# A change to a kernel

A Trainium2 kernel in raw Bass. Each change is traced through the code before it is run; then its result is given, and at the end why.

## The inputs

From the reference program:

~~~python
kernel_name = 'mk_dlrm_tower_d1_rec_r8_147a77'
~~~

The reference program's inputs, by name, type and shape:

~~~text
dense_ctx: float32 [512, 16]
ids: int32 [512, 16]
tbl_0: float32 [1250, 256]
tbl_1: float32 [1250, 256]
tbl_2: float32 [12500, 256]
tbl_3: float32 [1000, 256]
tbl_4: float32 [12500, 256]
tbl_5: float32 [1250, 256]
tbl_6: float32 [12500, 256]
tbl_7: float32 [1000, 256]
tbl_8: float32 [1250, 256]
tbl_9: float32 [1250, 256]
tbl_10: float32 [1250, 256]
tbl_11: float32 [12500, 256]
tbl_12: float32 [12500, 256]
tbl_13: float32 [1250, 256]
tbl_14: float32 [12500, 256]
tbl_15: float32 [12500, 256]
W_top1: float32 [64, 512]
b_top1: float32 [512]
W_top2: float32 [512, 256]
b_top2: float32 [256]
W_top3: float32 [256, 1]
L0_rec_Ws: float32 [3, 16, 256]
L0_rec_bs: float32 [3, 16]
~~~

## The kernel

This version passes the check below. Lines that stand in the diff are not repeated here, as marked.

~~~python
from contextlib import ExitStack
import numpy as np
import concourse.bass as bass
from concourse import mybir
F32 = mybir.dt.float32
# ... lines 6 to 11 stand in the diff
NT = 4
UB = NT * GB
NU = B // UB
NV = 4
EH = 64
NC = E // EH
NQ = 2
HB = UB // NQ
HC = P
CB = 2
SB = NQ * CB
NJ = 4
TR = P // NJ
PAIRS = F * (F - 1) // 2
# ... lines 26 to 31 stand in the diff
KROWS = ROWS + F
VOCAB = [1250, 1250, 12500, 1000, 12500, 1250, 12500, 1000, 1250, 1250, 1250, 12500, 12500, 1250,
# ... lines 34 to 56 stand in the diff
def psum_done(piece):
    _, phase, c = piece
# ... lines 59 to 75 stand in the diff
    with ctx:
        def sb(name, shape, dt=F32):
            return ctx.enter_context(nc.sbuf_tensor(name, shape, dt))
        def pb(name, shape):
            return ctx.enter_context(nc.psum_tensor(name, shape, F32))
        def sem(name):
            return ctx.enter_context(nc.semaphore(name))
        ids_sb = sb("ids_sb", [P, B // GB], I32)
        vocab_sb = sb("vocab_sb", [P, 3])
        idf = sb("idf", [P, B // GB])
        idw = sb("idw", [P, B // GB])
        idx = sb("idx", [P, B // GB], I32)
        X = sb("X", [P, NV, NT, E])
        XT = sb("XT", [P, NV, NQ, NC, HC])
        PR = sb("PR", [P, 2, NQ, NC, GB, COLS])
# ... lines 91 to 98 stand in the diff
        sel_sb = sb("sel_sb", [P, 2 * NJ, TR])
        w0_sb = sb("w0_sb", [P, NC, TR])
        w1l_sb = sb("w1l_sb", [P, NC, TR])
        w2l_sb = sb("w2l_sb", [P, NC, TR])
        b0row_sb = sb("b0row_sb", [1, TR])
        minus_half = sb("minus_half", [1, CB * F])
        bias_sb = sb("bias_sb", [P, 3])
        floor_sb = sb("floor_sb", [P, 3])
        lifted_sb = sb("lifted_sb", [P, 3])
        bias2 = sb("bias2", [P, 1])
        w1_sb = sb("w1_sb", [KROWS, H1])
        b1_sb = sb("b1_sb", [P, HC1])
        w2_sb = sb("w2_sb", [P, HC1, H2])
        b2_sb = sb("b2_sb", [P, HC2])
        w3_sb = sb("w3_sb", [P, HC2])
        H = sb("H", [KROWS, B])
        h1 = sb("h1", [P, HC1, B])
        h2 = sb("h2", [P, HC2, B])
        y_sb = sb("y_sb", [1, B])
        T = pb("T", [P, 2, NQ, NC, HC])
        Y = pb("Y", [P, 2, 512])
# ... lines 120 to 125 stand in the diff
        ident_in = sem("ident_in")
        bias_in = sem("bias_in")
        spread_in = sem("spread_in")
        consts_in = sem("consts_in")
        weights_in = sem("weights_in")
        dense_in = sem("dense_in")
        index_ready = sem("index_ready")
        dve_step = sem("dve_step")
        bias2_ready = sem("bias2_ready")
        minus_half_ready = sem("minus_half_ready")
        gathered = [[sem(f"gathered{v}{q}") for q in range(NQ)] for v in range(NV)]
        transposed = sem("transposed")
        xt_ready = sem("xt_ready")
        squared = sem("squared")
        dve_products = sem("dve_products")
        pool_products = sem("pool_products")
        u_ready = sem("u_ready")
        u_read = sem("u_read")
        y_ready = sem("y_ready")
        z0_ready = sem("z0_ready")
        mask_ready = sem("mask_ready")
        zx_ready = sem("zx_ready")
        zb_ready = sem("zb_ready")
# ... lines 149 to 157 stand in the diff
                eng.wait_ge(s, value)
        def halves_filled(n):
            return NQ * (n + 1)
        def dve_done(n, h=NQ - 1):
# ... lines 162 to 205 stand in the diff
            k, phase, c = piece
            if phase in (SELECT, OUTPUT):
                return H[0:ROWS, samples(k)] if phase == SELECT else y_sb[:, samples(k)]
            return (h1 if phase == HIDDEN1 else h2)[:, c, samples(k)]
        def piece_bias(piece):
            _, phase, c = piece
            return (b1_sb if phase == HIDDEN1 else b2_sb)[:, c:c + 1]
        block = ctx.enter_context(nc.Block())
        @block.sync
        def _(sp):
            sp.dma_start(ids_sb[:], ids).then_inc(ids_in, 16)
            sp.dma_start(ident_sb[:], ident).then_inc(ident_in, 16)
            sp.dma_start(bias_sb[:], bias).then_inc(bias_in, 16)
            for tile, src in ((w1l_sb, w1l), (w2l_sb, w2l), (w0_sb, w0), (mask_g_sb, mask_g),
                              (b0row_sb, b0row)):
                sp.dma_start(tile[:], src).then_inc(consts_in, 16)
            sp.wait_ge(xt_ready, 1)
            sp.dma_start(spread_sb[:], spread).then_inc(spread_in, 16)
            sp.wait_ge(xt_ready, 2 * NQ)
            for tile, src in ((sel_sb, sel), (w1_sb, w1), (b1_sb, b1), (w2_sb, w2), (b2_sb, b2),
# ... lines 226 to 232 stand in the diff
        def multiply(eng, pr, x0, x1, rect):
            h, f0, f1 = rect
            first = FIRST_PAIR[h]
            pr = pr[:, :, first:first + F // 2 * h].rearrange("q n (k f g) -> q n k f g", f=h, g=h)
            if (f0, f1) == (0, h):
                pr = pr.rearrange("q n k f g -> q n k (f g)")
            else:
                pr = pr[:, :, 0, f0:f1, :]
            x0 = x0.rearrange("q (n f x) -> q n f x", f=2 * h, x=1)[:, :, f0:f1, :]
            x1 = x1.rearrange("q (n x g) -> q n x g", g=2 * h, x=1)[:, :, :, h:2 * h]
            shape = [P, x0.shape[1], f1 - f0, h]
            return eng.tensor_tensor(pr, x0.broadcast_to(shape), x1.broadcast_to(shape), ALU.mult)
        def views(n, qs):
            if len(qs) == NQ:
                return (PR[:, n % 2, :, :, :, :].rearrange("q h c b s -> q (h c b) s"),
                        T[:, n % 2, :, :, :].rearrange("q h c n -> q (h c n)"),
                        XT[:, n % NV, :, :, :].rearrange("q h c n -> q (h c n)"))
            h = qs[0]
            return (PR[:, n % 2, h, :, :, :].rearrange("q c b s -> q (c b) s"),
                    T[:, n % 2, h, :, :].rearrange("q c n -> q (c n)"),
                    XT[:, n % NV, h, :, :].rearrange("q c n -> q (c n)"))
        @block.gpsimd
        def _(pool):
            def gather(n):
                wait(pool, transposed, halves_filled(n - NV))
                for g in range(NT):
                    pool.indirect_dma_start(
                        out=X[:, n % NV, g, :], out_offset=None, in_=table,
                        in_offset=bass.IndirectOffsetOnAxis(
                            ap=idx[:, NT * n + g:NT * n + g + 1], axis=0),
                    ).then_inc(gathered[n % NV][g // 2], 16)
            pool.wait_ge(index_ready, 1)
            gather(0)
            pool.wait_ge(index_ready, 2)
            gather(1)
            gather(2)
            for n in range(1, NU):
                wait(pool, y_ready, 2 * (n - 1))
                for qs in ([[0], [1]] if n == NU - 1 else [[0, 1]]):
                    pool.wait_ge(xt_ready, NQ * n + qs[-1] + 1)
                    pr, _, x = views(n, qs)
# ... lines 274 to 279 stand in the diff
                act.wait_ge(transposed, NQ * n + qs[-1] + 1)
                wait(act, dve_products, dve_done(n - NV))
                wait(act, pool_products, pool_done(n - NV))
                wait(act, u_ready, n - NV + 1)
                _, t, x = views(n, qs)
                act.activation(x, t, ACT.Copy).then_inc(xt_ready, len(qs))
            def square(n):
                wait(act, y_ready, 2 * (n - 1))
                act.wait_ge(xt_ready, halves_filled(n))
                pr, _, x = views(n, (0, 1))
                act.activation(pr[:, :, PAIRS:COLS], x.rearrange("q (n f) -> q n f", f=F), ACT.Square,
                               scale=ROOT_HALF).then_inc(squared, 1)
            def read_u(n):
                act.wait_ge(u_ready, n + 1)
                at = n * P
                act.activation(U[:, at:at + 3 * P].rearrange("q (k w) -> q k w", k=2)[:, :, 0:SB * F],
                               YD[:, 0:P].rearrange("q (k w) -> q k w", k=2), ACT.Copy)\
                    .then_inc(u_read, 1)
            def sum_y(n, h):
                act.wait_ge(y_ready, 2 * n + h + 1)
                for b in range(CB):
                    y = Y[:, h, b * COLS:(b + 1) * COLS]
                    k = CB * h + b
# ... lines 303 to 315 stand in the diff
                act.wait_ge(mlp_psum[k], psum_done(bank_done(piece)))
                if phase in (SELECT, OUTPUT):
                    ins = act.activation(piece_sbuf(piece), piece_psum(piece), ACT.Copy)
                else:
                    ins = act.activation(piece_sbuf(piece), piece_psum(piece), ACT.Relu,
                                         bias=piece_bias(piece))
                ins.then_inc(mlp_sbuf[k], 1)
            act.dma_start(vocab_sb[:], vocab).then_inc(vocab_in, 16)
            fill(0, (0,))
# ... lines 325 to 336 stand in the diff
                if n >= 1:
                    sum_y(n - 1, 0)
# ... lines 339 to 371 stand in the diff
            def link(ins):
                chain[0] += 1
                ins.then_inc(dve_step, 1)
                dve.wait_ge(dve_step, chain[0])
            dve.wait_ge(ids_in, 16)
            dve.wait_ge(vocab_in, 16)
            for cols in (slice(0, NT), slice(NT, B // GB)):
                link(dve.tensor_scalar(idw[:, cols], ids_sb[:, cols], 0.0, vocab_sb[:, 0:1], ALU.is_lt,
                                       ALU.mult))
                link(dve.scalar_tensor_tensor(out=idf[:, cols], in0=idw[:, cols],
                                              scalar=vocab_sb[:, 1:2], in1=ids_sb[:, cols],
                                              op0=ALU.add, op1=ALU.add))
                dve.tensor_scalar(idx[:, cols], idf[:, cols], vocab_sb[:, 1:2], vocab_sb[:, 2:3],
                                  ALU.max, ALU.min).then_inc(index_ready, 1)
            dve.memset(minus_half[:], -0.5).then_inc(minus_half_ready, 1)
            link(dve.memset(zz[:, 0, SB:2 * SB], 0.0))
            dve.wait_ge(bias_in, 16)
            dve.tensor_scalar(bias2[:], bias_sb[:, 0:1], 2.0, None, ALU.mult)\
# ... lines 390 to 433 stand in the diff
            for n in range(NU):
                wait(dve, y_ready, 2 * (n - 1))
                left = [(8, pool_rows(n), 8)] if pool_rows(n) < 8 else []
                if n == 0:
                    for q in range(NQ):
                        dve.wait_ge(xt_ready, q + 1)
                        for rect in [(4, 0, 4)] + left + [(2, 0, 2), (1, 0, 1)]:
                            last = products(n, [q], rect)
                    last.then_inc(dve_products, 1)
                elif n < NU - 1:
                    dve.wait_ge(xt_ready, halves_filled(n))
                    for rect in left:
                        products(n, [0, 1], rect)
# ... lines 447 to 492 stand in the diff
                wait(pe, xt_ready, halves_filled(n - 2))
                wait(pe, dve_products, dve_done(n - 2))
                for h in range(NQ):
                    pe.wait_ge(gathered[n % NV][h], 32 * (n // NV + 1))
                    for c in range(NC):
                        last = pe.transpose(
                            T[:, n % 2, h, c, :],
                            X[:, n % NV, 2 * h:2 * h + 2, :].rearrange("q g (e c) -> q c (g e)", c=NC)
                            [:, c, :], ident_sb[:])
                    last.then_inc(transposed, 1)
# ... lines 503 to 509 stand in the diff
                    wait_sbuf(pe, done)
                for piece in MLP_STEPS.get(n, []):
                    tower(piece)
                for l, w in enumerate((w1l_sb, w2l_sb)):
                    for c in range(NC):
                        for j in range(NJ):
                            last = pe.matmul(
                                YD[TR * j:TR * j + TR, SB * F * l:SB * F * (l + 1)], w[:, c, :],
                                XT[:, n % NV, :, c, CB * F * j:CB * F * (j + 1)],
                                start=c == 0, stop=c == NC - 1)
                last.then_inc(u_ready, 1)
            def contract(n, h):
                pe.wait_ge(dve_products, dve_done(n, h))
                wait(pe, pool_products, pool_done(n, h))
                pe.wait_ge(squared, n + 1)
                wait(pe, z0_ready, 2 * (n - 1) + h + 1)
                for c in range(NC):
                    for j in range(NJ):
                        pe.matmul(
                            Y[TR * j:TR * j + TR, h, 0:YC], w0_sb[:, c, :],
                            PR[:, n % 2, h, c, CB * j:CB * (j + 1), :].rearrange("q b s -> q (b s)"),
                            start=c == 0, stop=False)
                for j in range(NJ):
                    out_d = Y[TR * j:TR * j + TR, h, 0:YC].rearrange("q (b s) -> q b s", b=CB)
                    last = pe.matmul(out_d[:, :, PAIRS:COLS], b0row_sb[:],
# ... lines 535 to 560 stand in the diff
                        last = pe.matmul(to[:, :, 4 * h + j, :], sel_sb[:, 2 * j + h, :],
                                         src.rearrange("q n (d b) -> q n d b", b=CB),
                                         start=True, stop=True)
                return last
            def tower(piece):
                k, phase, c = piece
                to = piece_psum(piece)
# ... lines 568 to 574 stand in the diff
                elif phase == HIDDEN2:
                    for q in range(HC1):
                        wait_sbuf(pe, (k, HIDDEN1, q))
                        last = pe.matmul(to, w2_sb[:, q, c * P:(c + 1) * P], h1[:, q, cols],
                                         start=q == 0, stop=q == HC1 - 1)
                else:
                    for q in range(HC2):
                        wait_sbuf(pe, (k, HIDDEN2, q))
                        last = pe.matmul(to, w3_sb[:, q:q + 1], h2[:, q, cols], start=q == 0,
                                         stop=q == HC2 - 1)
                last.then_inc(mlp_psum[k], 1)
            pe.wait_ge(ident_in, 16)
            transpose(0)
            pe.wait_ge(consts_in, 16 * 5)
            pe.wait_ge(minus_half_ready, 1)
            transpose(1)
            for n in range(NU):
                if n >= 1:
                    contract(n - 1, 0)
                if n == 1:
                    pe.matmul(mask_g_ps, ident_sb[:], mask_g_sb[:], start=True, stop=True)\
                        .then_inc(mask_ready, 1)
                if n == 2:
                    pe.wait_ge(spread_in, 16)
                if n >= 2:
                    spread_rows(n - 2)
                if n >= 1:
# ... lines 602 to 634 stand in the diff
    p = np.arange(P)
    first = np.concatenate([[0], np.cumsum(VOCAB)[:-1]])
    vocab = np.stack([np.tile(v, GB) for v in (np.array(VOCAB), first, first + np.array(VOCAB) - 1)],
                     axis=1).astype(f32)
    def stationary(l):
        w = np.zeros((2, EH, NC, 2, F), f32)
        for h in range(2):
            w[h, :, :, h, :] = a["L0_rec_Ws"][l].T.reshape(EH, NC, F)
        return w.reshape(P, NC, TR)
    group = p // F
    sel = np.zeros((P, 2 * NJ, TR), f32)
    sel[p, group, p % F] = 1
    bs = a["L0_rec_bs"]
    w1 = np.zeros((KROWS, H1), f32)
    for l in range(3):
        w1[TR * l:TR * l + F] = a["W_top1"][F * l:F * l + F]
    w1[ROWS:] = a["W_top1"][3 * F:]
    return {
        "table": np.concatenate([a[f"tbl_{f}"] for f in range(F)], axis=0),
        "ids": a["ids"].reshape(B // GB, P).T, "vocab": vocab,
        "ident": np.eye(P, dtype=f32),
        "mask_g": (p[:, None] % F == np.arange(F)).astype(f32),
        "spread": (group[:, None] == group[None, :]).astype(f32),
        "sel": sel,
        "w0": stationary(0), "w1l": stationary(1), "w2l": stationary(2),
        "b0row": np.tile(bs[0], 2)[None, :],
        "bias": np.stack([np.tile(b, P // F) for b in bs], axis=1),
        "w1": w1, "b1": a["b_top1"].reshape(H1 // P, P).T,
        "w2": a["W_top2"].reshape(H1 // P, P, H2).transpose(1, 0, 2),
        "b2": a["b_top2"].reshape(H2 // P, P).T,
        "w3": a["W_top3"].reshape(H2 // P, P).T,
        "dense": a["dense_ctx"].T,
    }
def kernel(**inputs):
    import concourse.bacc as bacc
    from concourse.bass_utils import run_bass_kernel_spmd
    nc = bacc.Bacc("TRN2", target_bir_lowering=False, num_devices=1)
    arrays, args = {}, {}
    for name, v in layout(inputs).items():
        v = np.ascontiguousarray(v)
        arrays[f"in_{name}"] = v
        args[name] = nc.dram_tensor(f"in_{name}", v.shape, mybir.dt.from_np(v.dtype),
                                    kind="ExternalInput").ap()
    out = nc.dram_tensor("out_0", (1, B), F32, kind="ExternalOutput").ap()
    build(nc, out=out, **args)
    r = run_bass_kernel_spmd(nc, [arrays], core_ids=[0])
    return r.results[0]["out_0"].reshape(B, 1)
~~~

## The check

Each version is built for the chip and then run in the instruction-level simulator with its race detector on. The run must end, and the outputs must be finite and agree with the reference within bounds. A version can fail by a data race, a semaphore race, a deadlock, NaN or inf, wrong values, a read of memory that it has not written, or a refusal by the build. The simulator fills memory that was never written with NaN and refuses most reads of bytes that still belong to an earlier tile.

## Change 1, to the kernel above

~~~diff
--- before.py
+++ after.py
@@ -6,6 +6,7 @@
 I32 = mybir.dt.int32
 ACT = mybir.ActivationFunctionType
 ALU = mybir.AluOpType
+AX = mybir.AxisListType
 B, F, E = 512, 16, 256
 P = 128
 GB = P // F
@@ -26,6 +27,7 @@
 COLS = PAIRS + F
 YC = CB * COLS
 NS = NU + 1
+NPR = 3
 H1, H2 = 512, 256
 HC1, HC2 = H1 // P, H2 // P
 ROWS = 96
@@ -34,23 +36,30 @@
          12500, 12500]
 FIRST_PAIR = {8: 0, 4: 64, 2: 96, 1: 112}
 ROOT_HALF = float(np.sqrt(np.float32(0.5)))
-POOL_ROWS = {0: 0, NU - 2: 6, NU - 1: 6}
-TAIL_SHARE = {(NU - 2, 0): 2, (NU - 1, 0): 2, (NU, 1): 2}
-CU = 4
-CW = CU * UB
+POOL_ROWS = {0: 0, NU - 2: 6, NU - 1: 7}
+STAGES = [(s, l) for s in range(NU + 1) for l in range(2) if 0 <= s - l < NU]
+SPREADS = [tuple(h for h in STAGES if h[0] == s) for s in range(NU - 1)] + [(h,) for h in STAGES[-3:]]
+FOLDS = [((NU - 3, 1), (0, SB)), ((NU - 2, 1), (0, SB)), ((NU - 1, 1), (2, SB))]
+DVE_SUMS = [(NU - 1, 0), (NU, 1)]
+ACT_SUMS = [h for h in STAGES if (h, (0, SB)) not in FOLDS and h != (NU - 4, 1)]
+ACT_SUMS.insert(ACT_SUMS.index((NU - 3, 0)) + 1, (NU - 4, 1))
+DVE_BLOCKS = 2
+CHUNKS = [(0, 3), (3, 3), (6, 3), (9, 4), (13, 3)]
+LAST = len(CHUNKS) - 1
 SELECT, HIDDEN1, HIDDEN2, OUTPUT = range(4)
 FIRST_PIECE = (0, 1, 1 + HC1, 1 + HC1 + HC2)
-DVE_PIECES = [(2, HIDDEN1, 0), (2, HIDDEN1, 1), (3, HIDDEN1, 1), (3, HIDDEN1, 3), (3, HIDDEN2, 1)]
+DVE_PIECES = [(3, HIDDEN2, 0), (3, HIDDEN2, 1), (LAST, HIDDEN1, 1), (LAST, HIDDEN1, 3), (LAST, HIDDEN2, 1)]
+def layer_pieces(k, phase):
+    return [(k, phase, c) for c in range((1, HC1, HC2, 1)[phase])]
 MLP_STEPS = {
-    7: [(0, SELECT, 0)],
-    8: [(0, HIDDEN1, 0), (0, HIDDEN1, 1), (0, HIDDEN1, 2)],
-    9: [(0, HIDDEN1, 3)],
-    10: [(0, HIDDEN2, 0)],
-    11: [(0, HIDDEN2, 1), (1, SELECT, 0)],
-    12: [(1, HIDDEN1, 0), (1, HIDDEN1, 1), (1, HIDDEN1, 2)],
-    13: [(1, HIDDEN1, 3), (0, OUTPUT, 0)],
-    14: [(1, HIDDEN2, 0)],
-    15: [(1, HIDDEN2, 1), (2, SELECT, 0)],
+    6: layer_pieces(0, SELECT),
+    7: layer_pieces(0, HIDDEN1),
+    8: layer_pieces(0, HIDDEN2),
+    9: layer_pieces(0, OUTPUT) + layer_pieces(1, SELECT),
+    10: layer_pieces(1, HIDDEN1),
+    11: layer_pieces(1, HIDDEN2),
+    12: layer_pieces(1, OUTPUT) + layer_pieces(2, SELECT),
+    13: layer_pieces(2, HIDDEN1),
 }
 def pool_rows(n):
     return POOL_ROWS.get(n, 4)
@@ -59,17 +68,8 @@
     return FIRST_PIECE[phase] + c + 1
 def sbuf_done(piece):
     k, phase, c = piece
-    of = [(k, p, q) for p, n in enumerate((1, HC1, HC2, 1)) for q in range(n)]
+    of = sum((layer_pieces(k, p) for p in range(4)), [])
     return sum((q in DVE_PIECES) == (piece in DVE_PIECES) for q in of[:of.index(piece) + 1])
-def halves_of(s):
-    return [l for l in range(2) if 0 <= s - l < NU]
-def halves_before(s):
-    return sum(len(halves_of(k)) for k in range(s))
-def act_share(s, l):
-    return TAIL_SHARE.get((s, l), SB)
-STAGES = [(s, l) for s in range(NS) for l in halves_of(s)]
-ACT_SUMS = STAGES[:-4] + [(NU - 1, 0), (NU - 2, 1), (NU - 1, 1), (NU, 1)]
-OUTERS = STAGES
 def build(nc, table, ids, vocab, ident, mask_g, spread, sel, w0, w1l, w2l, b0row, bias,
           w1, b1, w2, b2, w3, dense, out):
     ctx = ExitStack()
@@ -91,8 +91,8 @@
         U = sb("U", [P, (NS + 2) * 2 * SB * F])
         zz = sb("zz", [P, NS + 1, 2 * SB])
         z2 = sb("z2", [P, NU, SB])
-        zx = sb("zx", [P, 2 * SB, F])
-        prod = sb("prod", [P, 2, 2 * SB, F, F])
+        zx = sb("zx", [P, 3 * SB, F])
+        prod = sb("prod", [P, NPR, 2 * SB, F, F])
         ident_sb = sb("ident_sb", [P, P])
         mask_g_sb = sb("mask_g_sb", [P, F])
         spread_sb = sb("spread_sb", [P, P])
@@ -120,6 +120,7 @@
         YD = pb("YD", [P, 512])
         ZB = pb("ZB", [P, 512])
         zb = ZB[:, 0:2 * SB * F].rearrange("q (b g) -> q b g", g=F)
+        zb_last = Y[:, 0, 0:SB * F].rearrange("q (b g) -> q b g", g=F)
         mask_g_ps = ZB[:, P:P + F]
         ids_in = sem("ids_in")
         vocab_in = sem("vocab_in")
@@ -149,9 +150,12 @@
         prod_ready = sem("prod_ready")
         act_summed = sem("act_summed")
         dve_summed = sem("dve_summed")
-        mlp_psum = [sem(f"mlp_psum{k}") for k in range(NU // CU)]
-        mlp_sbuf = [sem(f"mlp_sbuf{k}") for k in range(NU // CU)]
-        mlp_dve = [sem(f"mlp_dve{k}") for k in range(NU // CU)]
+        pool_step = sem("pool_step")
+        folded = sem("folded")
+        fold_summed = sem("fold_summed")
+        mlp_psum = [sem(f"mlp_psum{k}") for k in range(len(CHUNKS))]
+        mlp_sbuf = [sem(f"mlp_sbuf{k}") for k in range(len(CHUNKS))]
+        mlp_dve = [sem(f"mlp_dve{k}") for k in range(len(CHUNKS))]
         stored = sem("stored")
         def wait(eng, s, value):
             if value > 0:
@@ -162,44 +166,59 @@
             return n + 1 if n < NU - 1 else NU + h
         def pool_done(n, h=NQ - 1):
             return n if n < NU - 1 else NU - 1 + h
-        def stage_blocks(s):
-            ls = halves_of(s)
-            return SB * ls[0], SB * (ls[-1] + 1)
-        def outer_done(s, l):
-            return OUTERS.index((s, l)) + 1
-        def act_done(s, l):
-            return ACT_SUMS.index((s, l)) + 1
-        def dve_sums_done(s, l):
-            return sum(act_share(*k) < SB for k in STAGES[:STAGES.index((s, l)) + 1])
+        def blocks(halves):
+            return SB * halves[0][1], SB * (halves[-1][1] + 1)
+        def spread_of(half):
+            return [k for k, halves in enumerate(SPREADS) if half in halves][0]
+        def zx_of(halves):
+            b0, b1 = blocks(halves)
+            return zx[:, 2 * SB:3 * SB, :] if halves[0][0] == NU else zx[:, b0:b1, :]
+        def zb_of(halves):
+            b0, b1 = blocks(halves)
+            return zb_last if halves[0][0] == NU else zb[:, b0:b1, :]
+        def outer_done(half):
+            return STAGES.index(half) + 1
+        def wait_sums(eng, half):
+            if half in ACT_SUMS:
+                eng.wait_ge(act_summed, ACT_SUMS.index(half) + 1)
+            if half in DVE_SUMS:
+                eng.wait_ge(dve_summed, DVE_SUMS.index(half) + 1)
+            for k, (h, _) in enumerate(FOLDS):
+                if h == half:
+                    eng.wait_ge(fold_summed, k + 1)
+        def sum_to(half):
+            s, l = half
+            return zz[:, s + 1, SB:2 * SB] if l == 0 else z2[:, s - 1, :]
         def stage_u(s):
             return U[:, s * P:(s + 1) * P].rearrange("q (b f) -> q b f", f=F)
         def samples(k):
-            return slice(k * CW, (k + 1) * CW)
+            u0, nu = CHUNKS[k]
+            return slice(u0 * UB, (u0 + nu) * UB)
+        def width(k):
+            return CHUNKS[k][1] * UB
         T_bank = [[T[:, p, q, :, :].rearrange("q c n -> q (c n)") for q in range(NQ)]
                   for p in range(2)]
-        def slot(k):
-            return YD[:, P + CW * k:P + CW * (k + 1)]
         def piece_psum(piece):
             k, phase, c = piece
-            if k < 2 and (k, phase) != (1, OUTPUT) or (k, phase) == (2, SELECT):
-                pieces = [q for q in MLP_STEPS.values() if piece in q][0]
-                tile = slot(pieces.index(piece))
-            elif k == 1:
-                tile = slot(2)
-            elif k == 2:
-                tile = {HIDDEN1: T_bank[0][c // 2][:, CW * (c % 2):CW * (c % 2 + 1)],
-                        HIDDEN2: T_bank[1][c % 2][:, 0:CW],
-                        OUTPUT: slot(1)}[phase]
+            w = width(k)
+            step = [q for q in MLP_STEPS.values() if piece in q]
+            if step:
+                at = P + w * step[0].index(piece)
+                tile = YD[:, at:at + w]
+            elif phase == SELECT:
+                tile = YD[:, P:P + w] if k < LAST else YD[:, 2 * P:2 * P + w]
+            elif phase == HIDDEN1 and k < LAST:
+                tile = T_bank[1][c // 2][:, w * (c % 2):w * (c % 2 + 1)]
+            elif phase == HIDDEN1:
+                tile = (Y[:, 0, 0:w], Y[:, 1, 0:w], T_bank[1][0][:, 0:w], T_bank[1][1][:, 0:w])[c]
+            elif phase == HIDDEN2:
+                tile = T_bank[0][c][:, 0:w]
             else:
-                tile = {SELECT: slot(0),
-                        HIDDEN1: (Y[:, 0, 0:CW], Y[:, 1, 0:CW], T_bank[0][0][:, 0:CW],
-                                  T_bank[0][1][:, 0:CW])[c],
-                        HIDDEN2: T_bank[1][c % 2][:, 0:CW],
-                        OUTPUT: Y[:, 0, 0:CW]}[phase]
+                tile = Y[:, 0, 0:w] if k == LAST else YD[:, 3 * P:3 * P + w]
             return tile[0:ROWS, :] if phase == SELECT else tile[0:1, :] if phase == OUTPUT else tile
         def bank_done(piece):
             k, phase, c = piece
-            return (k, phase, c // 2 * 2 + 1) if (k, phase) == (2, HIDDEN1) else piece
+            return (k, phase, c // 2 * 2 + 1) if (k, phase) == (LAST - 1, HIDDEN1) else piece
         def wait_sbuf(eng, piece):
             eng.wait_ge((mlp_dve if piece in DVE_PIECES else mlp_sbuf)[piece[0]], sbuf_done(piece))
         def piece_sbuf(piece):
@@ -226,7 +245,7 @@
                               (w3_sb, w3)):
                 sp.dma_start(tile[:], src).then_inc(weights_in, 16)
             sp.dma_start(H[ROWS:KROWS, :], dense).then_inc(dense_in, 16)
-            for k in range(NU // CU):
+            for k in range(len(CHUNKS)):
                 wait_sbuf(sp, (k, OUTPUT, 0))
             sp.dma_start(out, y_sb[:]).then_inc(stored, 16)
             sp.wait_ge(stored, 16)
@@ -274,6 +293,21 @@
                     multiply(nc.gpsimd, pr, x, x, (8, 0, pool_rows(n))).then_inc(pool_products, 1)
                 if n < NU - 2:
                     gather(n + 2)
+            pool.wait_ge(bias_in, 16)
+            step = 0
+            for (s, l), (b0, b1) in FOLDS:
+                pool.wait_ge(prod_ready, outer_done((s, l)))
+                q = prod[:, s % NPR, SB * l + b0:SB * l + b1, :, :].rearrange("q b f g -> q b (f g)")
+                pool.tensor_scalar(q, q, bias_sb[:, l + 1:l + 2], 0.0, ALU.add, ALU.max)\
+                    .then_inc(pool_step, 1)
+                step += 1
+                pool.wait_ge(pool_step, step)
+                pool.tensor_tensor(q[:, :, 0:P], q[:, :, 0:P], q[:, :, P:2 * P], ALU.add)\
+                    .then_inc(pool_step, 1)
+                step += 1
+                pool.wait_ge(pool_step, step)
+                pool.tensor_tensor(q[:, :, 0:P // 2], q[:, :, 0:P // 2], q[:, :, P // 2:P], ALU.add)\
+                    .then_inc(folded, 1)
         @block.scalar
         def _(act):
             def fill(n, qs=(0, 1)):
@@ -303,13 +337,15 @@
                     last = act.activation(y, y, ACT.Relu, bias=bias2[:], scale=2.0,
                                           accum_out=zz[:, n, k:k + 1])
                 last.then_inc(z0_ready, 1)
-            def sum_prod(s, l, blocks=None):
-                act.wait_ge(prod_ready, outer_done(s, l))
-                for b in blocks or range(act_share(s, l)):
-                    q = prod[:, s % 2, SB * l + b, :, :]
-                    to = zz[:, s + 1, SB + b:SB + b + 1] if l == 0 else z2[:, s - 1, b:b + 1]
-                    last = act.activation(q, q, ACT.Relu, bias=bias_sb[:, l + 1:l + 2], accum_out=to)
-                if b == act_share(s, l) - 1:
+            def sum_prod(half, part=None):
+                s, l = half
+                mine = range(SB - DVE_BLOCKS if half in DVE_SUMS or half == (NU - 1, 1) else SB)
+                act.wait_ge(prod_ready, outer_done(half))
+                for b in part or mine:
+                    q = prod[:, s % NPR, SB * l + b, :, :]
+                    last = act.activation(q, q, ACT.Relu, bias=bias_sb[:, l + 1:l + 2],
+                                          accum_out=sum_to(half)[:, b:b + 1])
+                if b == mine[-1]:
                     last.then_inc(act_summed, 1)
             def evacuate(piece):
                 k, phase, c = piece
@@ -325,12 +361,12 @@
             fill(0, (1,))
             act.wait_ge(bias_in, 16)
             act.wait_ge(bias2_ready, 1)
-            for n in range(NU):
+            for n in range(NU - 1):
                 if n == 0:
                     fill(1)
                 if n >= 1:
                     read_u(n - 1)
-                if n == 8:
+                if n == 7:
                     act.wait_ge(weights_in, 16 * 6)
                 for piece in MLP_STEPS.get(n - 1, []):
                     evacuate(piece)
@@ -339,33 +375,38 @@
                 square(n)
                 if n >= 1:
                     sum_y(n - 1, 1)
-                if 1 <= n < NU - 1:
+                if n >= 1:
                     fill(n + 1)
-                if n >= 2:
-                    for l in halves_of(n - 2):
-                        sum_prod(n - 2, l)
+                for half in STAGES:
+                    if half[0] == n - 2 and half != (NU - 4, 1):
+                        sum_prod(half)
+            square(NU - 1)
+            read_u(NU - 2)
+            sum_y(NU - 2, 0)
+            sum_prod((NU - 3, 0))
+            sum_y(NU - 2, 1)
+            sum_prod((NU - 4, 1))
+            sum_y(NU - 1, 0)
+            sum_prod((NU - 2, 0), [0, 1])
+            sum_y(NU - 1, 1)
+            sum_prod((NU - 2, 0), [2])
             read_u(NU - 1)
-            for piece in MLP_STEPS[NU - 1]:
+            sum_prod((NU - 2, 0), [3])
+            evacuate((3, SELECT, 0))
+            sum_prod((NU - 1, 0))
+            evacuate((2, HIDDEN2, 0))
+            for piece in layer_pieces(3, HIDDEN1):
                 evacuate(piece)
-            sum_y(NU - 1, 0)
-            sum_prod(NU - 2, 0)
-            sum_y(NU - 1, 1)
-            evacuate((2, HIDDEN1, 2))
-            evacuate((2, HIDDEN1, 3))
-            sum_prod(NU - 2, 1, [0, 1])
-            sum_prod(NU - 1, 0)
-            sum_prod(NU - 2, 1, [2, 3])
-            evacuate((1, OUTPUT, 0))
-            sum_prod(NU - 1, 1)
-            sum_prod(NU, 1)
-            evacuate((3, SELECT, 0))
-            evacuate((2, HIDDEN2, 0))
             evacuate((2, HIDDEN2, 1))
-            evacuate((3, HIDDEN1, 0))
-            evacuate((3, HIDDEN1, 2))
             evacuate((2, OUTPUT, 0))
-            evacuate((3, HIDDEN2, 0))
+            sum_prod((NU - 1, 1))
+            sum_prod((NU, 1))
+            evacuate((LAST, SELECT, 0))
+            evacuate((LAST, HIDDEN1, 0))
+            evacuate((LAST, HIDDEN1, 2))
             evacuate((3, OUTPUT, 0))
+            evacuate((LAST, HIDDEN2, 0))
+            evacuate((LAST, OUTPUT, 0))
         @block.vector
         def _(dve):
             chain = [0]
@@ -390,44 +431,51 @@
                 .then_inc(bias2_ready, 1)
             link(dve.tensor_scalar(floor_sb[:], bias_sb[:], -1.0, None, ALU.mult))
             link(dve.tensor_scalar(lifted_sb[:], bias_sb[:], float(F * F), None, ALU.mult))
-            def wait_sums(s, l):
-                dve.wait_ge(act_summed, act_done(s, l))
-                wait(dve, dve_summed, dve_sums_done(s, l))
-            def spread_z(s):
-                b0, b1 = stage_blocks(s)
-                if s < NU:
+            def spread_z(halves):
+                s = halves[0][0]
+                b0, b1 = blocks(halves)
+                nb = b1 - b0
+                if (s, 0) in halves:
                     dve.wait_ge(z0_ready, 2 * (s + 1))
-                if s >= 1:
-                    wait_sums(s - 1, 0)
-                wait(dve, zb_ready, s)
-                nb = b1 - b0
+                if (s, 1) in halves:
+                    wait_sums(dve, (s - 1, 0))
+                wait(dve, zb_ready, SPREADS.index(halves))
                 dve.tensor_tensor(
-                    zx[:, b0:b1, :],
+                    zx_of(halves),
                     zz[:, s, b0:b1].rearrange("q (b x) -> q b x", x=1).broadcast_to([P, nb, F]),
                     mask_g_ps.rearrange("q (x g) -> q x g", x=1).broadcast_to([P, nb, F]),
                     ALU.mult).then_inc(zx_ready, 1)
-            def outer(s, ls):
-                if s >= 2:
-                    for l in halves_of(s - 2):
-                        wait_sums(s - 2, l)
-                dve.wait_ge(zb_ready, s + 1)
+            def outer(halves):
+                s = halves[0][0]
+                b0, b1 = blocks(halves)
+                nb = b1 - b0
+                for half in STAGES:
+                    if half[0] == s - NPR:
+                        wait_sums(dve, half)
+                dve.wait_ge(zb_ready, spread_of(halves[0]) + 1)
                 dve.wait_ge(u_read, min(s + 1, NU))
-                b0, b1 = SB * ls[0], SB * (ls[-1] + 1)
-                nb = b1 - b0
+                spread_b0 = blocks(SPREADS[spread_of(halves[0])])[0]
+                z = zb_of(SPREADS[spread_of(halves[0])])[:, b0 - spread_b0:b1 - spread_b0, :]
                 dve.tensor_tensor(
-                    prod[:, s % 2, b0:b1, :, :],
+                    prod[:, s % NPR, b0:b1, :, :],
                     stage_u(s)[:, b0:b1, :].rearrange("q b (f x) -> q b f x", x=1)
                     .broadcast_to([P, nb, F, F]),
-                    zb[:, b0:b1, :].rearrange("q b (x g) -> q b x g", x=1)
-                    .broadcast_to([P, nb, F, F]), ALU.mult).then_inc(prod_ready, len(ls))
-            def sum_prod(s, l):
-                dve.wait_ge(prod_ready, outer_done(s, l))
-                for b in range(act_share(s, l), SB):
-                    q = prod[:, s % 2, SB * l + b, :, :].rearrange("q f g -> q (f g)")
-                    to = zz[:, s + 1, SB + b:SB + b + 1] if l == 0 else z2[:, s - 1, b:b + 1]
+                    z.rearrange("q b (x g) -> q b x g", x=1)
+                    .broadcast_to([P, nb, F, F]), ALU.mult).then_inc(prod_ready, len(halves))
+            def sum_prod(half):
+                s, l = half
+                dve.wait_ge(prod_ready, outer_done(half))
+                for b in range(SB - DVE_BLOCKS, SB):
+                    q = prod[:, s % NPR, SB * l + b, :, :].rearrange("q f g -> q (f g)")
                     last = dve.tensor_scalar(q, q, floor_sb[:, l + 1:l + 2], lifted_sb[:, l + 1:l + 2],
-                                             ALU.max, ALU.add, accum_out=to)
+                                             ALU.max, ALU.add, accum_out=sum_to(half)[:, b:b + 1])
                 last.then_inc(dve_summed, 1)
+            def sum_fold(k):
+                (s, l), (b0, b1) = FOLDS[k]
+                dve.wait_ge(folded, k + 1)
+                q = prod[:, s % NPR, SB * l + b0:SB * l + b1, :, :].rearrange("q b f g -> q b (f g)")
+                dve.tensor_reduce(sum_to((s, l))[:, b0:b1], q[:, :, 0:P // 2], axis=AX.X, op=ALU.add)\
+                    .then_inc(fold_summed, 1)
             def products(n, qs, rect):
                 pr, t, x = views(n, qs)
                 return multiply(nc.vector, pr, t, x, rect)
@@ -447,46 +495,49 @@
                     if n == 2:
                         dve.wait_ge(mask_ready, 1)
                     if n >= 2:
-                        spread_z(n - 2)
+                        spread_z(SPREADS[n - 2])
                     products(n, [0, 1], (4, 0, 4))
                     if n >= 2:
-                        outer(n - 2, halves_of(n - 2))
+                        outer(SPREADS[n - 2])
                     products(n, [0, 1], (2, 0, 2))
                     products(n, [0, 1], (1, 0, 1)).then_inc(dve_products, 1)
                 else:
                     dve.wait_ge(xt_ready, halves_filled(n))
-                    for rect in left + [(4, 0, 4), (2, 0, 2)]:
+                    for rect in left + [(4, 0, 4)]:
                         products(n, [0], rect)
+                    spread_z(SPREADS[n - 2])
+                    products(n, [0], (2, 0, 2))
                     products(n, [0], (1, 0, 1)).then_inc(dve_products, 1)
-                    spread_z(n - 2)
-                    products(n, [1], (4, 0, 4))
-                    outer(n - 2, halves_of(n - 2))
-                    for rect in left + [(2, 0, 2)]:
+                    outer([(n - 2, 0)])
+                    outer([(n - 2, 1)])
+                    for rect in left + [(4, 0, 4)]:
                         products(n, [1], rect)
+                    spread_z(SPREADS[n - 1])
+                    products(n, [1], (2, 0, 2))
                     products(n, [1], (1, 0, 1)).then_inc(dve_products, 1)
             def evacuate(piece):
                 dve.wait_ge(mlp_psum[piece[0]], psum_done(bank_done(piece)))
                 dve.tensor_scalar(piece_sbuf(piece), piece_psum(piece), piece_bias(piece), 0.0,
                                   ALU.add, ALU.max).then_inc(mlp_dve[piece[0]], 1)
-            s = NU - 2
-            spread_z(s)
-            outer(s, [0])
-            outer(s, [1])
-            sum_prod(s, 0)
-            s = NU - 1
-            spread_z(s)
+            outer([(NU - 2, 0)])
+            outer([(NU - 2, 1)])
+            sum_fold(0)
+            spread_z(SPREADS[NU - 1])
+            outer([(NU - 1, 0)])
+            spread_z(SPREADS[NU])
+            sum_prod((NU - 1, 0))
+            spread_z(SPREADS[NU + 1])
+            outer([(NU - 1, 1)])
+            outer([(NU, 1)])
+            sum_prod((NU, 1))
+            sum_fold(1)
+            sum_fold(2)
             dve.wait_ge(weights_in, 16 * 6)
-            evacuate((2, HIDDEN1, 0))
-            evacuate((2, HIDDEN1, 1))
-            outer(s, [0])
-            sum_prod(s, 0)
-            spread_z(NU)
-            outer(s, [1])
-            outer(NU, [1])
-            sum_prod(NU, 1)
-            evacuate((3, HIDDEN1, 1))
-            evacuate((3, HIDDEN1, 3))
+            evacuate((3, HIDDEN2, 0))
+            evacuate((LAST, HIDDEN1, 1))
+            evacuate((LAST, HIDDEN1, 3))
             evacuate((3, HIDDEN2, 1))
+            evacuate((LAST, HIDDEN2, 1))
         @block.tensor
         def _(pe):
             def transpose(n):
@@ -503,7 +554,7 @@
             def layer_u(n):
                 pe.wait_ge(xt_ready, halves_filled(n))
                 wait(pe, u_read, n)
-                if n == 7:
+                if n == 6:
                     pe.wait_ge(weights_in, 16 * 6)
                     pe.wait_ge(dense_in, 16)
                 for done in MLP_STEPS.get(n - 1, []):
@@ -535,26 +586,28 @@
                                      minus_half[:].rearrange("q (b f) -> q b f", b=CB),
                                      start=False, stop=True)
                 last.then_inc(y_ready, 1)
-            def spread_rows(s):
-                b0, b1 = stage_blocks(s)
-                pe.wait_ge(zx_ready, s + 1)
-                if s >= 1:
-                    pe.wait_ge(prod_ready, outer_done(s - 1, halves_of(s - 1)[-1]))
-                pe.matmul(zb[:, b0:b1, :], spread_sb[:], zx[:, b0:b1, :], start=True, stop=True)\
+            def spread_rows(k):
+                halves = SPREADS[k]
+                pe.wait_ge(zx_ready, k + 1)
+                if halves[0][0] == NU:
+                    pe.wait_ge(z0_ready, 2 * NU)
+                elif k >= 1:
+                    pe.wait_ge(prod_ready, outer_done(SPREADS[k - 1][-1]))
+                pe.matmul(zb_of(halves), spread_sb[:], zx_of(halves), start=True, stop=True)\
                     .then_inc(zb_ready, 1)
-            def wait_sums(s, l):
-                pe.wait_ge(act_summed, act_done(s, l))
-                wait(pe, dve_summed, dve_sums_done(s, l))
             def select(k, l, n0, n1):
                 if l == 0:
                     pe.wait_ge(z0_ready, 2 * n1)
                 elif l == 1:
-                    wait_sums(n1 - 1, 0)
+                    wait_sums(pe, (n1 - 1, 0))
                 else:
-                    wait_sums(n1, 1)
+                    for half in STAGES:
+                        if half[1] == 1 and max(n0, n1 - 4) < half[0] <= n1:
+                            wait_sums(pe, half)
                 src = (zz[:, n0:n1, 0:SB], zz[:, n0 + 1:n1 + 1, SB:2 * SB], z2[:, n0:n1, :])[l]
                 to = piece_psum((k, SELECT, 0))
-                to = to[TR * l:TR * (l + 1), (n0 - CU * k) * UB:(n1 - CU * k) * UB]\
+                u0 = CHUNKS[k][0]
+                to = to[TR * l:TR * (l + 1), (n0 - u0) * UB:(n1 - u0) * UB]\
                     .rearrange("q (m s b) -> q m s b", s=UB // (NQ * CB), b=CB)
                 for j in range(NJ):
                     for h in range(2):
@@ -568,7 +621,7 @@
                 cols = samples(k)
                 if phase == SELECT:
                     for l in range(3):
-                        last = select(k, l, CU * k, CU * (k + 1))
+                        last = select(k, l, CHUNKS[k][0], sum(CHUNKS[k]))
                 elif phase == HIDDEN1:
                     wait_sbuf(pe, (k, SELECT, 0))
                     last = pe.matmul(to, w1_sb[:, c * P:(c + 1) * P], H[:, cols], start=True, stop=True)
@@ -602,33 +655,36 @@
                     contract(n - 1, 1)
                 if 1 <= n < NU - 1:
                     transpose(n + 1)
-                layer_u(n)
+                if n < NU - 1:
+                    layer_u(n)
             contract(NU - 1, 0)
             spread_rows(NU - 2)
             contract(NU - 1, 1)
-            for done in MLP_STEPS[NU - 1]:
-                wait_sbuf(pe, done)
+            layer_u(NU - 1)
+            spread_rows(NU - 1)
             pe.wait_ge(u_read, NU)
-            for c in range(HC1):
-                tower((2, HIDDEN1, c))
-            tower((1, OUTPUT, 0))
-            spread_rows(NU - 1)
-            wait_sbuf(pe, (1, OUTPUT, 0))
-            select(3, 0, 3 * CU, NU)
-            select(3, 1, 3 * CU, NU - 1)
-            select(3, 2, 3 * CU, NU - 2)
+            tower((3, SELECT, 0))
             tower((2, HIDDEN2, 0))
             spread_rows(NU)
+            for piece in layer_pieces(3, HIDDEN1):
+                tower(piece)
+            spread_rows(NU + 1)
             tower((2, HIDDEN2, 1))
-            select(3, 1, NU - 1, NU)
-            select(3, 2, NU - 2, NU).then_inc(mlp_psum[3], 1)
-            for c in range(HC1):
-                tower((3, HIDDEN1, c))
             tower((2, OUTPUT, 0))
-            for c in range(HC2):
-                tower((3, HIDDEN2, c))
             wait_sbuf(pe, (2, OUTPUT, 0))
+            u0 = CHUNKS[LAST][0]
+            select(LAST, 0, u0, NU)
+            select(LAST, 1, u0, NU)
+            select(LAST, 2, u0, NU - 2)
+            tower((3, HIDDEN2, 0))
+            select(LAST, 2, NU - 2, NU).then_inc(mlp_psum[LAST], 1)
+            for piece in layer_pieces(LAST, HIDDEN1):
+                tower(piece)
+            tower((3, HIDDEN2, 1))
+            for piece in layer_pieces(LAST, HIDDEN2):
+                tower(piece)
             tower((3, OUTPUT, 0))
+            tower((LAST, OUTPUT, 0))
 def layout(inputs):
     f32 = np.float32
     a = {k: np.asarray(v) for k, v in inputs.items()}
~~~

### Trace

1. Hunks in order.
- Constants: `AX`, `NPR = 3`, `POOL_ROWS` 7 for the last unit, `SPREADS`, `FOLDS`, `ACT_SUMS`, `DVE_SUMS`, five `CHUNKS`, new `DVE_PIECES` and `MLP_STEPS`.
- Helpers: `layer_pieces`, `sbuf_done`; the old stage helpers go.
- Buffers: `zx` 3*SB, `prod` three slots, `zb_last` in Y bank 0; semaphores `pool_step`, `folded`, `fold_summed`, five per `mlp_*`.
- `wait_sums`, `sum_to`, `samples`, and the bank map `piece_psum`/`bank_done`.
- sync: output waits over five chunks. gpsimd: fold loop. scalar: loop shortened by one trip, new tail.
- vector: spread and outer by halves, `sum_fold`, new tail. tensor: `spread_rows(k)`, `select`, new tail.

2. Numbers. NU = 16, SB = 4, F = 16, UB = 32. `STAGES` has 32 halves, and `outer_done((s, l))` is 2s+l. `SPREADS` holds indices 0 to 14 for stages 0 to 14, then 15: (15,0), 16: (15,1), 17: (16,1). The end of `ACT_SUMS` is (12,0), (13,0), (12,1), (14,0), (15,0), (15,1), (16,1). The scalar code sums (12,0) on trip n=14, then (13,0), (12,1), (14,0), (15,0), (15,1), (16,1). The counts agree.

3. Are three `prod` slots guarded? `outer` waits on both halves of stage s-3. For s=3 that is (0,0); for s=15 it is (12,0) and (12,1); for s=16 it is (13,0) and the fold of (13,1), `fold_summed` 1. Slot 16%3 = 1 = 13%3. The loop `if half[0] == s - NPR` closes it.

4. Pool fold: three in-place operations, all in SBUF, with `pool_step` waits between them and `folded` on the last. The vector reduce waits `folded` k+1 and reads columns 0:64, which sum 256 down to 64. For (15,1), ACT takes blocks 0,1 and Pool 2,3, so they are disjoint. The operands' memory is legal for Pool, since no PSUM is touched. `bias_sb` is awaited first.

5. ZB bank: can the vector engine read `mask_g_ps` while PE writes `zb`? `spread_z` k waits `zb_ready` k, and PE write k waits `zx_ready` k+1 and the previous outer. For k=16 PE waits `outer_done((15,0))` = 30, after which `spread_z(SPREADS[17])` waits `zb_ready` 17. Nothing overlaps. The k=17 write goes to Y bank 0 and waits `z0_ready` 32, so both last `sum_y` calls are over. A later start flag clears bits and not data, as the Trainium skill's PSUM page states, so the mask stays readable.

6. In-loop tower pieces. Chunk 0 HIDDEN1 has four pieces of 96 columns: 128+384 = 512, exactly the YD bank. At n=6 `select(0, 2, 0, 3)` waits (1,1), (2,1), (3,1); ACT sums (3,1) on trip 5, before it needs `u_ready` 7. At n=12 chunk 2's select needs (9,1), summed on trip 11. ACT evacuates step n only after `read_u(n)`, hence after every YD write of that layer, and `layer_u(n+1)` waits those evacuations. Step 13 is evacuated on trip 14, the last. Sound.

7. Does the tail deadlock? PE: spread 14, contract(15,1), layer_u(15), spread 15 needing `zx_ready` 16, supplied after `sum_fold(0)`, which needs only Pool. `u_read` 16 comes from ACT after (14,0) block 2. (3,SELECT) needs (10..13,1), the last from fold 1. Spread 16 needs the sum of (14,0); spread 17 needs (15,0), which ACT reaches after `evacuate((3, SELECT, 0))`, already issued by PE. `select(LAST, 2, 13, 14)` waits `fold_summed` 2, then (3,HIDDEN2,0), then folds 3 and (16,1). The vector engine reaches those with no evacuation in front. No cycle.

8. Evacuation counts. Chunk 3: ACT has SELECT, HIDDEN1 0..3, OUTPUT; vector has HIDDEN2 0, 1. Chunk 4: ACT has SELECT, HIDDEN1 0, 2, HIDDEN2 0, OUTPUT; vector has HIDDEN1 1, 3, HIDDEN2 1. Each matches the order in its queue.

9. PSUM reuse in the tail, bank by bank. `elif phase == HIDDEN2: tile = T_bank[0][c][:, 0:w]` serves chunks 2, 3 and 4.
- Chunk 2 to chunk 3: (2,OUTPUT) waits both (2,HIDDEN2) evacuations before (3,HIDDEN2,0) is issued. Ordered.
- T_bank[1]: (3,HIDDEN1) to (4,HIDDEN1, 2 and 3). `tower((3, HIDDEN2, 0))` waits all four evacuations first. Ordered.
- Y bank 0: (4,HIDDEN1,0) follows the sums of (16,1), hence the outer that read `zb_last`. Ordered.
- YD: (3,OUTPUT) follows the evacuation of (4,SELECT). Ordered.

10. Chunk 3 to chunk 4 in T_bank[0]: who orders the vector read of (3,HIDDEN2,c) before PE's rewrite? PE issues (3,HIDDEN2,0), select, (4,HIDDEN1,0..3), (3,HIDDEN2,1), (4,HIDDEN2,0), (4,HIDDEN2,1), and only then (3,OUTPUT), the one place that waits `mlp_dve[3]`.
The vector queue is `evacuate((3, HIDDEN2, 0))`, (4,HIDDEN1,1), (4,HIDDEN1,3), `evacuate((3, HIDDEN2, 1))`, (4,HIDDEN2,1).
For (4,HIDDEN2,0), q=0 waits only `mlp_sbuf[4]` for (4,HIDDEN1,0), an ACT evacuation. Before that PE knows vector progress only up to `fold_summed` 3, the instruction just ahead of the evacuation of (3,HIDDEN2,0). Its first matmul with start=True onto T_bank[0][0] is unordered against that read.

11. Bank T_bank[0][1] is tighter. (4,HIDDEN2,0) at q=3 needs `mlp_dve[4]` ≥ 2, raised by (4,HIDDEN1,3). The next vector instruction is the evacuation of (3,HIDDEN2,1), reading 128 columns of T_bank[0][1]. PE meanwhile finishes q=3 and starts (4,HIDDEN2,1), whose waits for (4,HIDDEN1,0..3) are already met, and writes 96 columns of the same bank. No semaphore tells PE that the read has ended. `bank_done` concerns the reader's start, not this overwrite. The PSUM page says a PE write with a vector read on one bank and quadrant is a collision.

12. Could an unseen line close it? The tower body is fully given by the diff context plus the printed lines, and holds only `wait_sbuf` of the same chunk k. ACT waits on neither `mlp_dve` semaphore before evacuating (4,HIDDEN1,0), so no transitive order exists.

13. Weighing: no earlier deadlock, illegal operand or unwritten read emerges. The write-after-read on T_bank[0], most sharply bank [0][1], lacks order on every schedule and sits close in time. The forecast is a data race between PE's chunk 4 HIDDEN2 matmuls and the vector evacuation of chunk 3 HIDDEN2.

Verdict before the run: it fails with a data race (chance of passing: 8 in 100).

### Result

The version failed with a data race.

~~~text
PsumBankConflict: PSUM bank conflict (core 0): PE WRITE(T) and the earlier DVE READ(T) both use PSUM bank 0, partitions 0-31, and nothing orders them: the earlier instruction is DVE instruction #129 and engine PE is only synchronized with DVE instructions through #128.
Prior Instruction I-1117 : DVE TensorScalarPtr wait:S[mlp_psum3]>=6 out=[dt.float32@h2_set+288:[[1024, 128], [1, 128]]] in=[dt.float32@T_set:[[2048, 128], [1, 128]], dt.float32@b2_sb_set:[[2, 128], [1, 1]], 0] op0=AluOpType.add reverse0=False op1=AluOpType.max reverse1=False apply_transpose=False is_tensor_scalar_addr=False is_scalar_tensor_tensor=False is_tensor_tensor_scan=False negate_second_output=False  update:S[mlp_dve3]++1
Current Instruction I-2980 :  PE Matmult wait:S[mlp_sbuf4]>=2 out=[dt.float32@T_set:[[2048, 128], [1, 96]]] in=[dt.float32@h1_set+416:[[2048, 128], [1, 96]], dt.float32@w2_sb_set:[[1024, 128], [1, 128]]] start_tensor_calc=True stop_tensor_calc=False tile_size=(128, 128) tile_position=(0, 0) 
~~~

## Trying a fix

Step 10 found this: DVE #129 is `evacuate((3, HIDDEN2, 0))`, #128 is `sum_fold(2)`, and I-2980 is `(LAST, HIDDEN2, 0)` rewriting bank 0. Step 11 names bank 1's twin. PE needs both `mlp_dve[3]` counts first; the existing `(3, OUTPUT, 0)` waits supply them if issued earlier.

~~~diff
--- before.py
+++ after.py
@@ -682,7 +682,7 @@
                 tower(piece)
             tower((3, HIDDEN2, 1))
+            tower((3, OUTPUT, 0))
             for piece in layer_pieces(LAST, HIDDEN2):
                 tower(piece)
-            tower((3, OUTPUT, 0))
             tower((LAST, OUTPUT, 0))
 def layout(inputs):
~~~

The moved call waits `mlp_dve[3]` up to 2, so both vector reads of `T_bank[0]` end before chunk 4 rewrites either bank. The vector evacuations ahead need only chunk 4 HIDDEN1 and `(3, HIDDEN2, 1)`, already issued, so no cycle forms. Its YD target is free, since chunk 4 HIDDEN1 waited for SELECT's evacuation. Counts per chunk keep their order. A later hidden fault or wrong values remain the small risk. Chance of passing: 90 in 100.

The patched version passed the check.

The pass confirms that the new place of `tower((3, OUTPUT, 0))` orders both rewrites; the patched version was not run on a chip. It adds slightly more order than needed: `(LAST, HIDDEN2, 0)` now waits for both chunk 3 evacuations and gives up its overlap with the second. The forecast's "need only chunk 4 HIDDEN1 and `(3, HIDDEN2, 1)`" is false: the first evacuation needs `(3, HIDDEN2, 0)`, also issued.

## Why change 1 failed

The deciding rule, from the message and the Trainium skill's PSUM page, is that accesses by two engines to one bank and quadrant must be ordered. By that page a chip does not arbitrate: an overlap raises `PSUM_COLLISION`, and colliding reads mostly return wrong data.

Before the change, `tower((2, OUTPUT, 0))` stood ahead of the chunk 3 HIDDEN2 loop, so its waits covered the previous readers of the shared banks.

The trace in hindsight. The trace's forecast was right, with the true cause. Step 10 decided it: it names the reported pair and PE's last known DVE point.

Step 2 is false in "`outer_done((s, l))` is 2s+l": that holds for stages 1 to 15 only. (0,0) gives 1, and (16,1) gives 32, not 33. The value 30 used in step 5 for (15,0) is right.

Step 12 is too wide in "holds only `wait_sbuf` of the same chunk k": the SELECT branch calls `select`, which waits on sums. For the HIDDEN2 branch, on which the case turns, it is right.

Step 11's second pair is likewise unordered in the code, though the message does not name it; the patched version orders both. Its pass supports the no-deadlock reading of step 7.

To carry over. When a change gives several pieces the same PSUM bank, check that each PE rewrite is ordered after the read of the previous piece, by a wait on the reading engine or through a chain of waits. A wait on the new piece's own inputs covers that read only where the increment it waits for is itself ordered after the read.
